# A change to a kernel

A Trainium2 kernel in raw Bass. Each change is traced through the code before it is run; then its result is given, and at the end why.

## The inputs

From the reference program:

~~~python
kernel_name = 'mk_flamingo_gated_d2_seqx_r8_0cca89'
~~~

The reference program's inputs, by name, type and shape:

~~~text
x: float32 [2, 512, 128]
ctx_1024: float32 [2, 32, 128]
mask_Bx1xSxS2_bk1: bool [2, 1, 512, 32]
g_xattn: float32 [2]
g_ffn: float32 [2]
L0_xattn_Wq: float32 [128, 128]
L0_xattn_bq: float32 [128]
L0_xattn_Wk: float32 [128, 128]
L0_xattn_bk: float32 [128]
L0_xattn_Wv: float32 [128, 128]
L0_xattn_bv: float32 [128]
L0_xattn_Wo: float32 [128, 128]
L0_xattn_bo: float32 [128]
L0_ffn_gamma1: float32 [128]
L0_ffn_Wq: float32 [128, 128]
L0_ffn_bq: float32 [128]
L0_ffn_Wdown: float32 [128, 64]
L0_ffn_bdown: float32 [64]
L0_ffn_Wup: float32 [64, 256]
L0_ffn_bup: float32 [256]
L0_ffn_Wo: float32 [128, 128]
L0_ffn_bo: float32 [128]
L0_ffn_gamma2: float32 [128]
L0_ffn_Wg: float32 [128, 8]
L0_ffn_bg: float32 [8]
L0_ffn_We: float32 [8, 128, 128]
L1_xattn_Wq: float32 [128, 128]
L1_xattn_bq: float32 [128]
L1_xattn_Wk: float32 [128, 128]
L1_xattn_bk: float32 [128]
L1_xattn_Wv: float32 [128, 128]
L1_xattn_bv: float32 [128]
L1_xattn_Wo: float32 [128, 128]
L1_xattn_bo: float32 [128]
L1_ffn_Wr: float32 [128, 64]
L1_ffn_br: float32 [64]
L1_ffn_Wup: float32 [64, 128, 32]
L1_ffn_bup: float32 [64, 32]
L1_ffn_Wgate: float32 [64, 128, 32]
L1_ffn_bgate: float32 [64, 32]
L1_ffn_Wdown: float32 [64, 32, 128]
L1_ffn_bdown: float32 [64, 128]
~~~

## The kernel

This version passes the check below. Parts that the changes do not touch are left out, as marked.

~~~python
from contextlib import ExitStack
import concourse.bass as bass
from concourse import mybir
ALU = mybir.AluOpType
ACT = mybir.ActivationFunctionType
AX = mybir.AxisListType
F32 = mybir.dt.float32
F32R = mybir.dt.float32r
U8 = mybir.dt.uint8
def at_least(eng, sem, value):
    if value > 0:
        eng.wait_ge(sem, value)
class Steps:
    def __init__(self, eng, sem):
        self.eng, self.sem, self.n = eng, sem, 0
    def mark(self, ins):
        ins.then_inc(self.sem, 1)
        self.n += 1
        return self.n
    def wait(self, n=None):
        self.eng.wait_ge(self.sem, self.n if n is None else n)
def gated_layers(nc, a, out):
    B, S, D = a["x"].shape
# ... lines 24 to 26 left out
    T = B * S
    P = 128
    NT = T // P
    TB = S // P
    L = a["L0_ffn_Wdown"].shape[1]
    E0 = a["L0_ffn_We"].shape[0]
    E1, _, EH = a["L1_ffn_Wup"].shape
    G = 64
    NG = T // G
    BUDGET = NG * 16
    NC = E1 * EH // P
# ... lines 38 to 41 left out
    SC = float(HD) ** -0.5
    HALF = T // 2
    GH = HALF // G
    assert P == D and B == 2 and HALF == S == 512 and 2 * E1 == P and H * C == 512
    with ExitStack() as ctx:
        def sb(name, shape, dt=F32):
            return ctx.enter_context(nc.sbuf_tensor(name, shape, dt))
        def bank(name):
            return ctx.enter_context(nc.psum_tensor(name, [P, 512], F32))
        def sem(name):
            return ctx.enter_context(nc.semaphore(name))
        def before(name, shape, dt=F32):
# ... lines 54 to 60 left out
        brow = sb("brow", [P, 8 * D + E0 + E1])
# ... lines 62 to 71 left out
        wr = sb("wr", [P, E1])
        w_up_gate = sb("w_up_gate", [P, 2, E1, EH])
        wup, wgate = w_up_gate[:, 0], w_up_gate[:, 1]
        wdn = sb("wdn", [P, NC, D])
        bdn = sb("bdn", [P, 2, D])
        bug_in = sb("bug_in", [2 * NC, P])
        bug = sb("bug", [P, 2, NC])
        ident = sb("ident", [P, P])
        row0 = sb("row0", [P, P])
        headmask = sb("headmask", [P, H])
        jmask = sb("jmask", [P, CH])
        eps = sb("eps", [P, 3])
        neg = sb("neg", [P, 1])
# ... lines 85 to 95 stand in the diff
        hg_high = sb("hg_high", [P, NC // 2, T])
        assert 2 * 2 * H * H * HD == NC // 2 * T
        hg_low = sb("hg_low", [P, NC // 2, T])
        early = hg_low[:, :, :].rearrange("p c t -> p (c t)")
        def hidden_values(c, b):
            return (hg_low, hg_high)[c // (NC // 2)][:, c % (NC // 2), b * HALF:(b + 1) * HALF]
        taken = [0]
        def shared(*dims):
            n = 1
            for d in dims:
                n *= d
            part = early[:, taken[0]:taken[0] + n]
# ... lines 108 to 110 left out
            return part.rearrange(f"p ({' '.join(names)}) -> p {' '.join(names)}", **dict(zip(names, dims)))
# ... lines 112 to 115 left out
        w_in = [shared(4, D) for _ in (0, 1)]
        kblk = [shared(B, H, C) for _ in (0, 1)]
# ... lines 118 to 156 left out
        grec = sb("grec", [P, NT])
        rmx = sb("rmx", [P, NT])
        rex = sb("rex", [P, 2, E1])
        rsum = sb("rsum", [P, NT])
        rrec = sb("rrec", [P, NT])
        rsc = sb("rsc", [P, TB, 2, E1])
        rT = sb("rT", [P, HALF])
        sorts = sb("sorts", [P, 2, HALF])
        sort = [sorts[:, i, :] for i in (0, 1)]
        gs = sb("gs", [P, GH])
# ... lines 167 to 173 stand in the diff
        cum = sb("cum", [P, HALF])
        eq = sb("eq", [P, HALF])
        fs = sb("fs", [P, HALF])
        silu = sb("silu", [P, 4, HALF])
        e = (e0, silu[:, 0:2, :])
        eT = (eT0, silu[:, 2:4, :])
        gsb = sb("gsb", [P, 3, HALF])
        FLAGS = 6
        larger = gsb[:, :, :].rearrange("p a t -> p (a t)").bitcast(mybir.dt.bfloat16).rearrange("p (k t) -> p k t", k=FLAGS)
        split_scores = sb("split_scores", [P, 2, HALF], F32R)
        fsr = sb("fsr", [P, 2, HALF], F32R)
        hgate = allgs[:, :].rearrange("p (e d) -> p e d", e=E0)
# ... lines 186 to 189 left out
        diag = fT[:, :].rearrange("p (c q) -> p c q", c=GH)
        res = allgs[:, :].rearrange("p (t d) -> p t d", t=NT)
        pTA, pTB, pS0, pS1, pE0, pE1, pO, pW = [bank(n) for n in ("pTA", "pTB", "pS0", "pS1", "pE0", "pE1", "pO", "pW")]
        pS, pE = (pS0, pS1), (pE0, pE1)
        BC = (pS0, pS1, pTA, pTB)
# ... lines 195 to 251 left out
        rT_done = sem("rT_done")
        den_ps = sem("den_ps")
        up_ps = sem("up_ps")
        gate_ps = sem("gate_ps")
        silu_done = sem("silu_done")
        hg_done = sem("hg_done")
        rT_low = sem("rT_low")
        compared = sem("compared")
        counted = sem("counted")
        mask_done = sem("mask_done")
# ... lines 262 to 267 stand in the diff
        h_done = sem("h_done")
        down_used = sem("down_used")
        res_done = sem("res_done")
        BO0, BOF, BO1, BV0, BV1, BQKV = (i * D for i in range(6))
        BG = BQKV + 3 * D
        BR = BG + E0
        ORDER = {
            "tensor": """
                AY0 SV0 AQ0 SU0+1 AY1 AS0 AQ1+1 AY2 AS1 SU2 AT0 AQ2 SU4 AV0 SU5 AY3 AS2 AO0 AT1 AP0 AQ3 AV1 AT2 AO1+1 AP1
# ... lines 277 to 309 left out
        SPARE = {(word[:2], int(word[2:])): int(n) for word, _, n in ORDER["tensor"] if n}
        ORDER = {engine: [(word[:2], int(word[2:])) for word, _, _ in words] for engine, words in ORDER.items()}
        IN_BANK = {"TA": "AY AQ BY CY CQ DY", "TB": "SU AO BO BT CO", "S": "AS BK CS DL",
                   "E": "AT BX BZ CT", "O": "AV BM CV", "W": "SV AP BP BL CP"}
        place, use, uses = {}, {}, {}
        for group, steps_in in IN_BANK.items():
            names = ("S0", "S1") if group == "S" else (group,)
            for k, step in enumerate(s for s in ORDER["tensor"] if s[0] in steps_in.split()):
# ... lines 318 to 322 left out
        bank_of = dict(score_bank, TA=pTA, TB=pTB, E=pE0, O=pO, W=pW)
        spare_values = ones[:, 0:256].bitcast(mybir.dt.bfloat16)
# ... lines 325 to 332 left out
        UNITS = [(c, b) for c in range(NC) for b in range(2)]
        SORT = []
        k = 2
        while k <= HALF:
# ... lines 337 to 342 left out
        MERGE = [(HALF, HALF // 2), (HALF, HALF // 4), (HALF, HALF // 8)]
        assert MERGE[-1][1] == G
        block = ctx.enter_context(nc.Block())
        @block.sync
        def _(sp):
# ... lines 348 to 378 left out
            for i, w in enumerate(("bup", "bgate")):
                sp.dma_start(bug_in[i * NC:(i + 1) * NC, :],
                             a["L1_ffn_" + w].rearrange("(c j) h -> c (j h)", j=EC)).then_inc(ld_bug, 16)
            for name, at, n in (("L0_ffn_bq", BQKV, D), ("L0_ffn_bo", BOF, D), ("L0_ffn_bg", BG, E0),
                                ("L1_xattn_bo", BO1, D), ("L1_ffn_br", BR, E1)):
                sp.dma_start(brow[0:1, at:at + n], row(name)).then_inc(ld_rows[2], 16)
# ... lines 385 to 391 left out
            for b in range(2):
                sp.dma_start(bdn[b * E1:(b + 1) * E1, b, :], a["L1_ffn_bdown"]).then_inc(ld_up, 16)
# ... lines 394 to 399 left out
        def _(pool):
            steps = Steps(pool, pool_steps)
            def mask_from(tile, value, *selects):
                steps.mark(nc.gpsimd.memset(tile, value))
                for op, fill, base, pattern, mult in selects:
                    steps.wait()
                    steps.mark(nc.gpsimd.affine_select(out=tile, in_=tile, compare_op=op, fill=fill, base=base,
                                                       pattern=pattern, channel_multiplier=mult))
            mask_from(ident[:, :], 0.0, (ALU.not_equal, 1.0, 0, [[-1, P]], 1))
            steps.wait()
            nc.gpsimd.memset(neg[:, :], -1e9).then_inc(consts, 1)
            mask_from(row0[:, :], 0.0, (ALU.not_equal, 1.0, 0, [[0, P]], 1))
            mask_from(jmask[:, :], 1.0, (ALU.is_ge, 0.0, 0, [[-C, CH]], 1),
                      (ALU.is_ge, 0.0, C - 1, [[C, CH]], -1))
            mask_from(headmask[:, :], 1.0, (ALU.is_ge, 0.0, 0, [[-HD, H]], 1),
                      (ALU.is_ge, 0.0, HD - 1, [[HD, H]], -1))
            steps.wait()
            nc.gpsimd.memset(ones[:, :], 1.0).then_inc(consts, 1)
            def block_keys(l):
                pool.wait_ge(kT_done[l], 1)
                for b in range(B):
                    nc.gpsimd.tensor_tensor(
                        kblk[l][:, b, :, :],
                        kT[l][:, b * C:(b + 1) * C].unsqueeze(1).to_broadcast([P, H, C]),
                        headmask[:, :].unsqueeze(2).to_broadcast([P, H, C]), ALU.mult).then_inc(kblk_done, 1)
            block_keys(0)
            mask_from(swap[:, :], 0.0, (ALU.not_equal, 1.0, E1, [[-1, P]], 1), (ALU.not_equal, 1.0, -E1, [[-1, P]], 1))
            mask_from(samehalf[:, :].rearrange("p (b e) -> p b e", b=2), 1.0,
                      (ALU.is_ge, 0.0, 0, [[-E1, 2], [0, E1]], 1), (ALU.is_ge, 0.0, E1 - 1, [[E1, 2], [0, E1]], -1))
            mask_from(low2high[:, :].rearrange("p (b e) -> p b e", b=2), 1.0,
                      (ALU.is_ge, 0.0, E1 - 1, [[0, 2], [0, E1]], -1), (ALU.is_ge, 0.0, -1, [[1, 2], [0, E1]], 0))
            mask_from(upto[:, :], 1.0, (ALU.is_ge, 0.0, 0, [[1, P]], -1))
            steps.wait()
# ... lines 433 to 441 stand in the diff
                pool.wait_ge(ld_ffn0, 16 * 10)
                nc.gpsimd.tensor_scalar(wqkv[:, 0:D], fq_in[:, :], gam[:, 0:1], None, ALU.mult).then_inc(scaled0, 1)
                nc.gpsimd.tensor_scalar(wg[:, :], wg[:, :], gam[:, 1:2], None, ALU.mult).then_inc(scaled0, 1)
                we2 = we[:, :, :].rearrange("p e f -> p (e f)")
                pool.wait_ge(tg_done, 1)
                nc.gpsimd.tensor_scalar(we2, we2, gam[:, 1:2], tg[:, 2:3], ALU.mult, ALU.mult).then_inc(scaled0, 1)
            def normalise_b(t):
                pool.wait_ge(rstd_done[1], t + 1)
                nc.gpsimd.tensor_scalar(yAB[:, t, :], x[:, t, :], mv[:, NT + t, 0:1], ustd[:, t:t + 1],
                                        ALU.subtract, ALU.mult).then_inc(yB_done, 1)
            def mul_qk(t):
# ... lines 453 to 456 left out
                nc.gpsimd.tensor_tensor(prod[:, t % 2, :].rearrange("p (h g d) -> p h g d", h=H, g=H),
                                        q.unsqueeze(2).to_broadcast([P, H, H, HD]),
                                        k.unsqueeze(1).to_broadcast([P, H, H, HD]), ALU.mult).then_inc(mulqk, 1)
            def mul_av(t):
# ... lines 461 to 464 left out
                nc.gpsimd.tensor_tensor(prov[:, t % 2, :].rearrange("p (h d g) -> p h d g", h=H, d=HD),
                                        w.unsqueeze(2).to_broadcast([P, H, HD, H]),
                                        v.unsqueeze(1).to_broadcast([P, H, HD, H]), ALU.mult).then_inc(mulav, 1)
            def normalise_c(t):
# ... lines 469 to 471 left out
                nc.gpsimd.tensor_scalar(yC[:, t % 2, :], x[:, t, :], mv[:, n, 0:1], rstd[:, n:n + 1],
                                        ALU.subtract, ALU.mult).then_inc(yC_done, 1)
            for step, t in ORDER["gpsimd"]:
                {"SC": scale_weights, "KB": lambda _: block_keys(1), "BN": normalise_b, "BQ": mul_qk, "BA": mul_av,
# ... lines 476 to 478 left out
            for part in range(2):
                steps.wait()
                ins = nc.gpsimd.affine_select(out=spread_of, in_=spread_of.bitcast(F32), compare_op=ALU.not_equal, fill=1.0,
                                              base=-E1 * part, pattern=[[-EC, NC], [-1, EC], [0, EH]], channel_multiplier=1)
                if part == 0:
# ... lines 484 to 486 left out
            nc.gpsimd.tensor_tensor(split_scores[:, 1, :], rT[:, :], split_scores[:, 0, :].bitcast(F32),
                                    ALU.subtract).then_inc(rT_low, 1)
            pool.wait_ge(mask_done, 1)
            pool.wait_ge(fs_done, 2)
            nc.gpsimd.tensor_tensor(fs[:, :], gt[:, :], rT[:, :], ALU.mult).then_inc(fs_whole, 1)
        @block.scalar
        def _(act):
# ... lines 494 to 496 left out
            for i, g in enumerate(("g_xattn", "g_ffn")):
# ... lines 498 to 502 left out
            for name, at in (("L0_xattn_bv", BV0), ("L0_xattn_bo", BO0)):
                act.dma_start(brow[0:1, at:at + D], a[name].rearrange("(a n) -> a n", a=1)).then_inc(ld_rows[0], 16)
# ... lines 505 to 507 left out
            def setup0():
                act.wait_ge(setup_ps, 3)
                nc.scalar.activation(wT[0][:, 0, :], pE[0][:, 0:D], ACT.Copy).then_inc(wT_done, 1)
                nc.scalar.activation(wT[0][:, 2:4, :].rearrange("p i n -> p (i n)"), pE[0][:, D:3 * D],
                                     ACT.Copy).then_inc(wT_done, 1)
# ... lines 513 to 515 left out
            def weights_ready(k):
                in_bank(act, "SU", k)
                if k == 0:
                    nc.scalar.activation(wT[1][:, 0:3, :].rearrange("p i n -> p (i n)"), pTB[:, P:P + 3 * D],
                                         ACT.Copy).then_inc(emptied["TB"], 1)
                elif k == 1:
                    steps.mark(nc.scalar.activation(wT[1][:, 3, :], pTB[:, P:2 * P], ACT.Copy))
                    act.wait_ge(ld_b[1], 32)
                    steps.mark(nc.scalar.mul(bqs[:, 1:2], bcol[:, 2:3], SC))
                    nc.scalar.activation(bug[:, :, :].rearrange("p i c -> p (i c)"), pTB[:, 2 * P:2 * P + 2 * NC],
                                         ACT.Copy).then_inc(emptied["TB"], 1)
                elif k == 2:
                    nc.scalar.activation(kT[1][:, :], pTB[:, P:P + B * C], ACT.Identity, bias=bcol[:, 3:4]).then_inc(kT_done[1], 1)
                    nc.scalar.activation(wdT[:, :], pTB[0:L, 2 * P:2 * P + D], ACT.Copy).then_inc(emptied["TB"], 1)
                elif k == 4:
                    kv = pTB[:, P:P + 2 * D].rearrange("p (g k d) -> p k g d", g=H, k=2)
                    steps.mark(nc.scalar.activation(wqkv[:, D:2 * D].rearrange("p (g d) -> p g d", g=H), kv[:, 0], ACT.Copy,
                                                    scale=gam[:, 0:1]))
                    nc.scalar.activation(wqkv[:, 2 * D:3 * D].rearrange("p (d g) -> p g d", g=H), kv[:, 1], ACT.Copy,
                                         scale=gam[:, 0:1]).then_inc(emptied["TB"], 1)
            def rstd_of(stage, t):
                n = stage * NT + t
                act.wait_ge(stats[stage], t + 1)
                logs = steps.mark(nc.scalar.activation(lnv[:, n:n + 1], mv[:, n, 1:2], ACT.Ln, bias=eps[:, 0:1]))
                steps.wait(logs)
                nc.scalar.activation(rstd[:, n:n + 1], lnv[:, n:n + 1], ACT.Exp, scale=-0.5).then_inc(rstd_done[stage], 1)
            def scales_b(t):
# ... lines 543 to 547 left out
                nc.scalar.activation(ustd[:, t:t + 1], lnu[:, t:t + 1], ACT.Exp, scale=-0.5).then_inc(rstd_done[1], 1)
# ... lines 549 to 551 left out
                nc.scalar.activation(ratio[:, t:t + 1], lnu[:, t:t + 1], ACT.Exp, bias=half_ln[:, t:t + 1],
                                     scale=0.5).then_inc(ratio_done, 1)
            def copy_yT(stage, t):
# ... lines 555 to 561 left out
                nc.scalar.activation(dst, pTA[:, 0:P], ACT.Copy).then_inc(emptied["TA"], 1)
            def copy_q(l, t):
                in_bank(act, ("AQ", "CQ")[l], t)
                in_bank(act, ("AS", "CS")[l], t - 2)
                nc.scalar.activation(qT[:, l, t % 2, :], pTA[:, 256:256 + P], ACT.Identity,
                                     bias=bqs[:, l:l + 1], scale=SC).then_inc(emptied["TA"], 1)
# ... lines 568 to 570 left out
            def copy_eT(l, t):
                in_bank(act, ("AT", "CT")[l], t)
                in_bank(act, ("AV", "CV")[l], t - 2)
                nc.scalar.activation(eT[l][:, t % 2, :], pE0[:, :], ACT.Copy).then_inc(emptied["E"], 1)
            def copy_oT(stage, t):
                in_bank(act, "ABC"[stage] + "O", t)
                in_bank(act, "ABC"[stage] + "P", t - 2)
                nc.scalar.activation(oT[:, stage, t % 2, :], pTB[:, 0:P], ACT.Copy).then_inc(emptied["TB"], 1)
            def copy_qkv(t):
                in_bank(act, "BK", t)
                at_least(act, mulav, t - 3)
                nc.scalar.activation(qkv[:, t % 4, :], score_bank[place["BK", t]][:, 0:3 * D],
                                     ACT.Copy).then_inc(emptied[place["BK", t]], 1)
            def head_exponentials(t):
# ... lines 585 to 587 left out
                nc.scalar.activation(eB[:, t % 2, :], sB[:, t % 2, :], ACT.Exp, scale=SC).then_inc(eB_done, 1)
            def normalise_h2(t):
                act.wait_ge(xp_copied, t + 1)
                steps.mark(nc.scalar.activation(sq[:, :], xp[:, t % 2, :], ACT.Square, accum_out=ssq[:, t:t + 1]))
                steps.wait()
                steps.mark(nc.scalar.activation(lns[:, t:t + 1], ssq[:, t:t + 1], ACT.Ln, bias=eps[:, 2:3], scale=1.0 / D))
                steps.wait()
                steps.mark(nc.scalar.activation(rms[:, t:t + 1], lns[:, t:t + 1], ACT.Exp, scale=-0.5))
                steps.wait()
                in_bank(act, "BT", t - 2)
                nc.scalar.activation(h2[:, t % 2, :], xp[:, t % 2, :], ACT.Copy, scale=rms[:, t:t + 1]).then_inc(h2_done, 1)
            def copy_h2T(t):
                in_bank(act, "BT", t)
                in_bank(act, "BL", t - 1)
                nc.scalar.activation(h2T[:, :], pTB[:, P:2 * P], ACT.Copy).then_inc(emptied["TB"], 1)
            def gate_exponentials(t):
                act.wait_ge(gmx_done, t + 1)
                nc.scalar.activation(gex[:, t % 2, :], pW[:, 256:256 + E0], ACT.Exp, bias=gmx[:, t:t + 1],
                                     accum_out=gsum[:, t:t + 1]).then_inc(emptied["W"], 1)
            def gate_inputs(half, t):
                read_out(act, "BL", t)
                in_bank(act, ("BX", "BZ")[half], t - 1)
                for k in range(half * E0 // 2, (half + 1) * E0 // 2):
                    ins = nc.scalar.activation(hgate[:, k, :], h2[:, t % 2, :], ACT.Copy, scale=gex[:, t % 2, k:k + 1])
                ins.then_inc(hgate_done[half], 1)
            def copy_hgT(half, t):
                in_bank(act, ("BX", "BZ")[half], t)
                in_bank(act, "BM", t - 1)
                nc.scalar.activation(hgateT[:, half * 512:(half + 1) * 512], pE0[:, :], ACT.Copy).then_inc(emptied["E"], 1)
            def router_exponentials(t):
                act.wait_ge(rmx_done, t + 1)
                at_least(act, rsc_done, t - 1)
                nc.scalar.activation(rex[:, t % 2, :], score_bank[place["DL", t]][:, 0:E1], ACT.Exp, bias=rmx[:, t:t + 1],
                                     accum_out=rsum[:, t:t + 1]).then_inc(emptied[place["DL", t]], 1)
            def rest_of_rstd(_):
# ... lines 623 to 634 left out
                 "BH": normalise_h2, "BT": copy_h2T, "BL": gate_exponentials,
                 "BF": lambda t: gate_inputs(0, t), "BG": lambda t: gate_inputs(1, t),
                 "BX": lambda t: copy_hgT(0, t), "BZ": lambda t: copy_hgT(1, t), "BM": lambda t: rstd_of(2, t),
                 "CY": lambda t: copy_yT(2, t), "CQ": lambda t: copy_q(1, t), "CS": lambda t: exponentials(1, t),
                 "CT": lambda t: copy_eT(1, t), "CO": lambda t: copy_oT(2, t), "CP": lambda t: rstd_of(3, t),
                 "DY": lambda t: copy_yT(3, t), "DL": router_exponentials}[step](t)
            act.wait_ge(rT_ps, 1)
            nc.scalar.activation(rT[:, :], pTB[:, :], ACT.Copy).then_inc(rT_done, 1)
            nc.scalar.activation(split_scores[:, 0, :], pTB[:, :], ACT.Copy).then_inc(rT_done, 1)
            for u, (c, b) in enumerate(UNITS):
# ... lines 645 to 653 stand in the diff
            transpose = nc.tensor.transpose
            def bias(dst, row):
                mm(dst, row0[:, :], row, start=True, stop=False)
            def values(l, b, dst):
                at = (BV0, BV1)[l]
                bias(dst, brow[:, at:at + D])
                return mm(dst, ctx4[:, b, :, :].rearrange("p j k -> p (j k)"), wT[l][:, 2, :], start=False, stop=True)
            pe.wait_ge(consts, 1)
            pe.wait_ge(ld_ctx, 16)
            transpose(pO[:, 0:B * C], ctx_in[:, :], ident[0:B * C, 0:B * C]).then_inc(setup_ps, 1)
            pe.wait_ge(ld_w[0][0], 16)
            transpose(pE1[:, 0:D], w_in[0][:, 1, :], ident[:, :]).then_inc(setup_ps, 1)
# ... lines 666 to 668 left out
            for k, i in enumerate((0, 2, 3)):
                m = transpose(pE0[:, k * D:(k + 1) * D], w_in[0][:, i, :], ident[:, :])
            m.then_inc(setup_ps, 1)
            mm(pTA[:, 0:B * C], wT[0][:, 1, :], ctxT[:, :]).then_inc(setup_ps, 1)
            def keep_busy(step, t):
                if (step, t) in SPARE:
                    bank_free(pe, step, t)
                    for _ in range(SPARE[step, t]):
                        mm(bank_of[place[step, t]][:, :], spare_values[:, 0:P], spare_values)
            def values0(_):
# ... lines 679 to 681 left out
                values(0, 0, pW[:, 0:D])
                values(0, 1, pW[:, D:2 * D]).then_inc(filled["W"], 1)
            def weights_ready(k):
                bank_free(pe, "SU", k)
                if k == 0:
                    pe.wait_ge(ld_w[1][0], 16)
                    pe.wait_ge(ld_w[1][1], 48)
                    for i in range(3):
                        m = transpose(pTB[:, P + i * D:P + (i + 1) * D], w_in[1][:, i, :], ident[:, :])
                elif k == 1:
                    pe.wait_ge(ld_bug, 32)
                    transpose(pTB[:, P:2 * P], w_in[1][:, 3, :], ident[:, :])
                    m = transpose(pTB[:, 2 * P:2 * P + 2 * NC], bug_in[:, :], ident[0:2 * NC, 0:2 * NC])
                elif k == 2:
                    read_out(pe, "SU", 0)
                    pe.wait_ge(ld_ffn0, 16 * 10)
                    mm(pTB[:, P:P + B * C], wT[1][:, 1, :], ctxT[:, :])
                    m = transpose(pTB[0:L, 2 * P:2 * P + D], fdown_in[:, :], ident[:, :])
                elif k == 3:
                    read_out(pe, "SU", 0)
                    pe.wait_ge(ld_rows[1], 16)
                    values(1, 0, pTB[:, P:P + D])
                    m = values(1, 1, pTB[:, P + D:P + 2 * D])
                elif k == 4:
                    read_out(pe, "SU", 2)
                    m = mm(pTB[:, P:P + 2 * D], wdT[:, :], fup_in[:, :])
                elif k == 5:
                    pe.wait_ge(ld_ffn0, 16 * 10)
                    m = mm(pTB[0:1, P:P + 2 * D], bdown_col[:, :], fup_in[:, :])
                m.then_inc(filled["TB"], 1)
            def transpose_y(stage, t):
# ... lines 713 to 717 left out
                transpose(pTA[:, 0:P], src, ident[:, :]).then_inc(filled["TA"], 1)
            def queries(l, t):
# ... lines 720 to 728 left out
                mm(pTA[:, 256:256 + P], wT[l][:, 0, :], yT[:, 2 * l, t % 2, :]).then_inc(filled["TA"], 1)
            def scores(l, t):
# ... lines 731 to 734 left out
                mm(score_bank[place[s + "S", t]][:, :], qT[:, l, t % 2, :],
                   kblk[l][:, b, :, :].rearrange("p h k -> p (h k)")).then_inc(filled[place[s + "S", t]], 1)
            def transpose_e(l, t):
# ... lines 738 to 741 left out
                for c in range(HC):
                    m = transpose(pE0[:, c * P:(c + 1) * P], e[l][:, t % 2, c * P:(c + 1) * P], ident[:, :])
                m.then_inc(filled["E"], 1)
            def attend(l, t):
# ... lines 746 to 751 left out
                for c in range(HC):
                    m = mm(pO[:, c * w9:(c + 1) * w9], eT[l][:, t % 2, c * P:(c + 1) * P],
                           vblk[l][:, b, c, :, :].rearrange("p j d -> p (j d)"))
                m.then_inc(filled["O"], 1)
            def transpose_o(stage, t):
# ... lines 757 to 761 left out
                transpose(pTB[:, 0:P], o[:, stage, t % 2, :], ident[:, :]).then_inc(filled["TB"], 1)
            def project_o(stage, t):
# ... lines 764 to 767 left out
                at = (BO0, BOF, BO1)[stage]
                w = (wT[0][:, 3, :], fo[:, :], wT[1][:, 3, :])[stage]
                bias(pW[:, 0:D], brow[:, at:at + D])
                read_out(pe, step + "O", t)
                mm(pW[:, 0:D], oT[:, stage, t % 2, :], w, start=False, stop=True).then_inc(filled["W"], 1)
            def heads_qkv(t):
                bank = score_bank[place["BK", t]]
# ... lines 775 to 778 left out
                bias(bank[:, 0:3 * D], brow[:, BQKV:BQKV + 3 * D])
# ... lines 780 to 783 left out
                mm(bank[:, 0:3 * D], yT[:, 1, t % 2, :], wqkv[:, :], start=False, stop=True).then_inc(filled[place["BK", t]], 1)
            def transpose_h2(t):
                pe.wait_ge(h2_done, t + 1)
                bank_free(pe, "BT", t)
                transpose(pTB[:, P:2 * P], h2[:, t % 2, :], ident[:, :]).then_inc(filled["TB"], 1)
            def gate_logits(t):
                bank_free(pe, "BL", t)
                bias(pW[:, 256:256 + E0], brow[:, BG:BG + E0])
                read_out(pe, "BT", t)
                mm(pW[:, 256:256 + E0], h2T[:, :], wg[:, :], start=False, stop=True).then_inc(filled["W"], 1)
            def transpose_gated(half, t):
                pe.wait_ge(hgate_done[half], t + 1)
                bank_free(pe, ("BX", "BZ")[half], t)
                for k in range(E0 // 2):
                    m = transpose(pE0[:, k * P:(k + 1) * P], hgate[:, half * E0 // 2 + k, :], ident[:, :])
                m.then_inc(filled["E"], 1)
            def experts(t):
# ... lines 801 to 803 left out
                for k in range(E0):
                    m = mm(pO[:, P:2 * P], hgateT[:, k * P:(k + 1) * P], we[:, k, :], start=k == 0, stop=k == E0 - 1)
                m.then_inc(filled["O"], 1)
            def router(t):
                bank = score_bank[place["DL", t]]
                bank_free(pe, "DL", t)
                bias(bank[:, 0:E1], brow[:, BR:BR + E1])
# ... lines 811 to 813 left out
                mm(bank[:, 0:E1], yTD[:, t * P:(t + 1) * P], wr[:, :], start=False, stop=True).then_inc(filled[place["DL", t]], 1)
# ... lines 815 to 827 left out
            def transpose_scores():
                pe.wait_ge(rsc_done, NT)
                for j in range(TB):
                    m = transpose(pTB[:, j * P:(j + 1) * P], rsc[:, j, :, :].rearrange("p b e -> p (b e)"), ident[:, :])
                m.then_inc(rT_ps, 1)
            def hidden_product(dst, c, which, b):
                weights = (wup, wgate)[which][:, c * EC:(c + 1) * EC, :].rearrange("p j h -> p (j h)")
                return mm(dst, weights, yTD[:, b * HALF:(b + 1) * HALF])
            pe.wait_ge(ld_up, 16 * 5)
            for name, count in uses.items():
                pe.wait_ge(emptied[name], count)
            pe.wait_ge(oB_done, NT)
            pe.wait_ge(xp_copied, NT)
            pe.wait_ge(xp_done, NT)
            for u, (c, b) in enumerate(UNITS):
                at_least(pe, silu_done, u - 1)
                hidden_product(pS[b][:, :], c, 0, b).then_inc(up_ps, 1)
                if u == 0:
# ... lines 846 to 856 stand in the diff
                for k in range(TB):
                    c = f // GH * TB + k
# ... lines 859 to 882 stand in the diff
                if c == 0:
                    pe.wait_ge(fs_done, 2 * (b + 1))
                mm(BC[u % 4][:, :], sel[:, c, :], fsr[:, b, :]).then_inc(bc_ps, 1)
            for u in range(4):
                spread(u)
            for u, (c, b) in enumerate(TAIL):
                if u + 4 < len(TAIL):
                    spread(u + 4)
                if u == 5:
                    pe.wait_ge(fs_whole, 1)
                    for j in range(TB):
                        m = mm(pO[:, 2 * j:2 * j + 2], fs[:, j * P:(j + 1) * P], halfcol[:, :])
                    m.then_inc(den_ps, 1)
                pe.wait_ge(h_done, u + 1)
                for j in range(TB):
                    tokens = slice(j * P, (j + 1) * P)
                    if c == NC - 1:
                        mm(pE[b][:, tokens], fs[:, tokens], bdn[:, b, :], start=False, stop=False)
                    m = mm(pE[b][:, tokens], hidden_values(c, b)[:, tokens], wdn[:, c, :],
# ... lines 902 to 904 left out
        def _(dve):
# ... lines 906 to 908 left out
            for k, val in enumerate((1e-5, 1e-11, 1e-6)):
                v.memset(eps[:, k:k + 1], val).then_inc(eps_set, 1)
            v.memset(bdn[E1:P, 0, :], 0.0).then_inc(bdn_zero, 1)
            v.memset(bdn[0:E1, 1, :], 0.0).then_inc(bdn_zero, 1)
            def masked_values(l, b, src):
                vv = src.rearrange("p (c j d) -> p c j d", c=HC, j=CH)
                v.tensor_copy(vblk[l][:, b, :, :, HD], jmask[:, :].unsqueeze(1).to_broadcast([P, HC, CH]))
                v.tensor_tensor(vblk[l][:, b, :, :, 0:HD], vv,
                                jmask[:, :].unsqueeze(1).unsqueeze(3).to_broadcast([P, HC, CH, HD]),
                                ALU.mult).then_inc(vblk_done, 1)
            def setup0():
                dve.wait_ge(setup_ps, 1)
                v.tensor_copy(ctxT[:, :], pO[:, 0:B * C]).then_inc(ctx_done, 1)
                v.tensor_copy(ctx4[:, :, :, :], pO[:, 0:B * C].rearrange("p (b k) -> p b k", b=B).unsqueeze(2)
                              .to_broadcast([P, B, CH, C])).then_inc(ctx_done, 1)
                dve.wait_ge(setup_ps, 2)
                v.tensor_copy(wT[0][:, 1, :], pE[1][:, 0:D]).then_inc(wk_done, 1)
            def weights_ready(k):
                in_bank(dve, "SU", k)
                if k == 3:
                    for b in range(B):
                        masked_values(1, b, pTB[:, P + b * D:P + (b + 1) * D])
                    dve.wait_ge(vblk_done, 4)
                    v.memset(scale3[:, 0, 0:1], 0.0).then_inc(emptied["TB"], 1)
                elif k == 5:
                    kvp = pTB[0:1, P:P + 2 * D].rearrange("p (g k d) -> p k g d", g=H, k=2)
                    kvb = bup_row[:, :].rearrange("p (g k d) -> p k g d", g=H, k=2)
                    dve.wait_ge(ld_ffn0, 16 * 10)
                    steps.mark(v.tensor_tensor(brow[0:1, BQKV + D:BQKV + 2 * D].rearrange("p (g d) -> p g d", g=H),
                                               kvp[:, 0], kvb[:, 0], ALU.add))
                    steps.wait()
                    v.tensor_tensor(brow[0:1, BQKV + 2 * D:BQKV + 3 * D].rearrange("p (d g) -> p g d", g=H),
                                    kvp[:, 1], kvb[:, 1], ALU.add).then_inc(emptied["TB"], 1)
            def values0(_):
                dve.wait_ge(consts, 2)
                in_bank(dve, "SV", 0)
                for b in range(B):
                    masked_values(0, b, pW[:, b * D:(b + 1) * D])
# ... lines 947 to 949 left out
            def statistics(stage, *tiles):
# ... lines 951 to 953 left out
                for k, t in enumerate(tiles):
                    steps.wait(first + k)
                    v.bn_aggr(mv[:, stage * NT + t, :], st6[:, stage * NT + t, :]).then_inc(stats[stage], 1)
            def normalise(stage, t):
# ... lines 958 to 962 left out
                v.tensor_scalar(dst, x[:, t, :], mv[:, n, 0:1], rstd[:, n:n + 1],
                                ALU.subtract, ALU.mult).then_inc((yA_done, None, None, yD_done)[stage], 1)
            def rest_of_statistics(_):
                dve.wait_ge(ld_x[1], 16)
                statistics(0, *range(TB, NT))
            def rest_of_normalise(_):
                for t in range(TB, NT):
                    normalise(0, t)
            def shifted_scores(l, t):
                s = "AC"[l]
                bank = place[s + "S", t]
                s3 = score_bank[bank][:, :].rearrange("p (h k) -> p h k", h=H)
                in_bank(dve, s + "S", t)
                if l == 1:
                    if t == 0:
                        dve.wait_ge(ld_mask, 16)
                    steps.mark(v.copy_predicated(s3, maskt[:, t, :].unsqueeze(1).to_broadcast([P, H, C]),
# ... lines 980 to 984 left out
                v.tensor_tensor(e[l][:, t % 2, :].rearrange("p (h k) -> p h k", h=H), s3,
                                mx[:, 2 * l, t % 2, :].unsqueeze(2).to_broadcast([P, H, C]),
                                ALU.subtract).then_inc(emptied[bank], 1)
            def attended(l, t):
# ... lines 989 to 999 left out
                v.tensor_tensor(o[:, stage, t % 2, :].rearrange("p (h d) -> p h d", h=H), o9[:, :, 0:HD],
                                rec[:, stage, t % 2, :].unsqueeze(2).to_broadcast([P, H, HD]),
                                ALU.mult).then_inc(emptied["O"], 1)
            def attention_added(l, t):
                s = "AC"[l]
                in_bank(dve, s + "P", t)
                v.scalar_tensor_tensor(out=x[:, t, :], in0=pW[:, 0:D], scalar=tg[:, l:l + 1], in1=x[:, t, :],
                                       op0=ALU.mult, op1=ALU.add).then_inc(emptied["W"], 1)
                read_out(dve, s + "P", t)
                statistics(2 * l + 1, t)
            def head_scores(t):
                dve.wait_ge(mulqk, t + 1)
                at_least(dve, sB_done, t)
                v.tensor_reduce(score_ps, prod[:, t % 2, :].rearrange("p (s d) -> p s d", d=HD),
                                AX.X, ALU.add).then_inc(redqk, 1)
# ... lines 1015 to 1022 left out
            def head_sums(t):
                dve.wait_ge(eB_done, t + 1)
                v.tensor_reduce(den[:, 1, t % 2, :], eB[:, t % 2, :].rearrange("p (h g) -> p h g", h=H),
                                AX.X, ALU.add).then_inc(sumB, 1)
# ... lines 1027 to 1029 left out
            def head_values(t):
                dve.wait_ge(mulav, t + 1)
                at_least(dve, oB_done, t)
                v.tensor_reduce(oraw, prov[:, t % 2, :].rearrange("p (s g) -> p s g", g=H),
                                AX.X, ALU.add).then_inc(redav, 1)
# ... lines 1035 to 1037 left out
                v.tensor_tensor(o[:, 1, t % 2, :].rearrange("p (h d) -> p h d", h=H),
                                oraw.rearrange("p (h d) -> p h d", h=H),
                                rec[:, 1, t % 2, :].unsqueeze(2).to_broadcast([P, H, HD]),
                                ALU.mult).then_inc(oB_done, 1)
            def heads_added(t):
# ... lines 1043 to 1047 left out
                v.scalar_tensor_tensor(out=xp_ps, in0=yAB[:, t, :], scalar=ratio[:, t:t + 1], in1=pW[:, 0:D],
                                       op0=ALU.mult, op1=ALU.add).then_inc(emptied["W"], 1)
# ... lines 1050 to 1052 left out
                v.scalar_tensor_tensor(out=x[:, t, :], in0=xp_ps, scalar=tg[:, 2:3], in1=x[:, t, :],
                                       op0=ALU.mult, op1=ALU.add).then_inc(xp_done, 1)
            def gate_maximum(t):
                in_bank(dve, "BL", t)
                v.tensor_reduce(gmx[:, t:t + 1], pW[:, 256:256 + E0], AX.X, ALU.max, negate=True).then_inc(gmx_done, 1)
            def experts_added(t):
# ... lines 1059 to 1063 left out
                v.scalar_tensor_tensor(out=x[:, t, :], in0=pO[:, P:2 * P], scalar=grec[:, t:t + 1], in1=x[:, t, :],
                                       op0=ALU.mult, op1=ALU.add).then_inc(emptied["O"], 1)
                read_out(dve, "BM", t)
                statistics(2, t)
            def router_maximum(t):
                in_bank(dve, "DL", t)
                v.tensor_reduce(rmx[:, t:t + 1], score_bank[place["DL", t]][:, 0:E1], AX.X, ALU.max,
                                negate=True).then_inc(rmx_done, 1)
            def router_scores(t):
# ... lines 1073 to 1075 left out
                v.tensor_scalar(rsc[:, t % TB, t // TB, :], rex[:, t % 2, :], rrec[:, t:t + 1], None,
                                ALU.mult).then_inc(rsc_done, 1)
# ... lines 1078 to 1082 left out
            v.tensor_scalar(kT[0][:, :], pTA[:, 0:B * C], bcol[:, 1:2], None, ALU.add).then_inc(kT_done[0], 1)
# ... lines 1084 to 1110 left out
            def hidden_units(first, last):
                for u in range(first, last):
                    c, b = UNITS[u]
                    dve.wait_ge(gate_ps, u + 1)
                    dve.wait_ge(silu_done, u + 1)
                    v.scalar_tensor_tensor(out=hidden_values(c, b), in0=pE[b][:, :], scalar=bug[:, 1, c:c + 1],
                                           in1=silu[:, u % 4, :], op0=ALU.add, op1=ALU.mult).then_inc(hg_done, 1)
            src = rT
            stage_no = 0
            units = 0
            for k, j in SORT:
# ... lines 1122 to 1124 left out
                due = max(0, min(len(UNITS), (stage_no - 2) * len(UNITS) // (len(SORT) - 2)))
# ... lines 1126 to 1128 left out
            lo, hi = slice(0, E1), slice(E1, P)
# ... lines 1130 to 1133 left out
            steps.mark(v.tensor_tensor(dst[lo, :], src[lo, :], other[lo, ::-1], ALU.max))
            steps.mark(v.tensor_tensor(dst[hi, :], src[hi, :], other[hi, ::-1], ALU.min))
            src = dst
            stage_no += 1
            steps.wait()
            for k, j in MERGE:
                exchange(src, sort[stage_no % 2], k, j)
                src = sort[stage_no % 2]
                stage_no += 1
                steps.wait()
# ... lines 1144 to 1158 stand in the diff
            dve.wait_ge(counted, 2 * GH)
            steps.mark(v.tensor_copy(count, pE0[:, 0:GH]))
            steps.wait()
# ... lines 1162 to 1200 stand in the diff
                of = slice(b * E1, (b + 1) * E1)
                for part in range(2):
                    v.tensor_tensor(fsr[part * E1:(part + 1) * E1, b, :], gt[of, :],
                                    split_scores[of, part, :].bitcast(F32), ALU.mult).then_inc(fs_done, 1)
            chosen_scores(0)
            dve.wait_ge(hg_done, len(UNITS))
            def results(b):
                dve.wait_ge(down_used, NC * (b + 1))
                for j in range(TB):
                    t = b * TB + j
                    v.scalar_tensor_tensor(out=res[:, t, :], in0=pE[b][:, j * P:(j + 1) * P],
                                           scalar=rden[:, b, j:j + 1], in1=x[:, t, :],
                                           op0=ALU.mult, op1=ALU.add).then_inc(res_done, 1)
            for u, (c, b) in enumerate(TAIL):
                dve.wait_ge(bc_ps, u + 1)
                part = hidden_values(c, b)
                v.tensor_tensor(part, BC[u % 4][:, :], part, ALU.mult).then_inc(h_done, 1)
                if u == 4:
                    chosen_scores(1)
                if u == 9:
                    dve.wait_ge(den_ps, 1)
                    steps.mark(v.tensor_scalar(rden[:, :, :], pO[:, 0:2 * TB].rearrange("p (j b) -> p b j", b=2),
                                               1e-6, None, ALU.add))
# ... lines 1224 to 1226 left out
                    steps.mark(v.tensor_scalar(rden[:, :, :], scale3[:, :, :], tg[:, 3:4], None, ALU.mult))
# ... lines 1228 to 1246 left out
~~~

## The check

Each version is built for the chip and then run in the instruction-level simulator with its race detector on. The run must end, and the outputs must be finite and agree with the reference within bounds. A version can fail by a data race, a semaphore race, a deadlock, NaN or inf, wrong values, a read of memory that it has not written, or a refusal by the build. The simulator fills memory that was never written with NaN and refuses most reads of bytes that still belong to an earlier tile.

## Change 1, to the kernel above

~~~diff
--- before.py
+++ after.py
@@ -85,11 +85,12 @@
         ones = sb("ones", [P, 512])
         swap = sb("swap", [P, P])
         pair = sb("pair", [P, P])
-        swap_high = sb("swap_high", [P, P])
+        pair_eq = sb("pair_eq", [P, P])
+        less = sb("less", [P, HALF])
         one_bf = sb("one_bf", [P, 1], mybir.dt.bfloat16)
-        samehalf = sb("samehalf", [P, P])
-        low2high = sb("low2high", [P, P])
-        upto = sb("upto", [P, P])
+        samehalf = sb("samehalf", [P, P], mybir.dt.bfloat16)
+        low2high = sb("low2high", [P, P], mybir.dt.bfloat16)
+        upto = sb("upto", [P, P], mybir.dt.bfloat16)
         sel = sb("sel", [P, NC, P], F32R)
         halfcol = sb("halfcol", [P, 2])
         products = before("products", [P, 2, 2, H * H * HD])
@@ -167,7 +168,7 @@
         gmin = sb("gmin", [P, GH])
         allgs = sb("allgs", [P, 2 * HALF])
         small = sb("small", [P, 16, GH])
-        lmax = sb("lmax", [1, 4])
+        tied = sb("tied", [P, 2, GH], mybir.dt.bfloat16)
         st2 = sb("st2", [P, 8])
         gt = sb("gt", [P, HALF])
         other = gt
@@ -262,6 +263,9 @@
         fs_whole = sem("fs_whole")
         pick_vec = sem("pick_vec")
         pick_ps = sem("pick_ps")
+        diag_done = sem("diag_done")
+        allgs_ps = sem("allgs_ps")
+        compared_thr = sem("compared_thr")
         allgs_done = sem("allgs_done")
         fs_done = sem("fs_done")
         bc_ps = sem("bc_ps")
@@ -433,9 +437,10 @@
             steps.mark(nc.gpsimd.tensor_tensor(upto[:, :], upto[:, :], samehalf[:, :], ALU.mult))
             steps.wait()
             steps.mark(nc.gpsimd.tensor_tensor(upto[:, :], upto[:, :], samehalf[:, :], ALU.subtract))
-            mask_from(pair[:, :], 0.0, (ALU.not_equal, 1.0, 0, [[-1, P]], 1), (ALU.not_equal, 1.0, E1, [[-1, P]], 1),
-                      (ALU.not_equal, 1.0, -E1, [[-1, P]], 1))
-            mask_from(swap_high[:, :], 0.0, (ALU.not_equal, 1.0, E1, [[-1, P]], 1))
+            mask_from(pair[:, :], 0.0, (ALU.not_equal, -0.5, 0, [[-1, P]], 1), (ALU.not_equal, -0.5, E1, [[-1, P]], 1),
+                      (ALU.not_equal, -0.5, -E1, [[-1, P]], 1))
+            mask_from(pair_eq[:, :], 0.0, (ALU.not_equal, -0.5, 0, [[-1, P]], 1), (ALU.not_equal, 0.5, E1, [[-1, P]], 1),
+                      (ALU.not_equal, -0.5, -E1, [[-1, P]], 1))
             nc.gpsimd.memset(one_bf[:, :], 1.0)
             mask_from(halfcol[:, :], 1.0, (ALU.is_ge, 0.0, 0, [[-E1, 2]], 1), (ALU.is_ge, 0.0, E1 - 1, [[E1, 2]], -1))
             def scale_weights(_):
@@ -645,9 +650,12 @@
                 act.wait_ge(up_ps, u + 1)
                 at_least(act, hg_done, u - 3)
                 nc.scalar.activation(silu[:, u % 4, :], pS[b][:, :], ACT.Silu, bias=bug[:, 0, c:c + 1]).then_inc(silu_done, 1)
-            for b in range(2):
-                act.wait_ge(pick_ps, b + 1)
-                nc.scalar.activation(allgs[:, b * HALF:(b + 1) * HALF], (pTA, pTB)[b][:, :], ACT.Copy).then_inc(allgs_done, 1)
+            for part, (bank, at, n) in enumerate(((pTA, 0, 256), (pW, 256, 256), (pTB, 512, 512))):
+                act.wait_ge(allgs_ps, part + 1)
+                nc.scalar.activation(allgs[:, at:at + n], bank[:, 0:n], ACT.Copy).then_inc(allgs_done, 1)
+            act.wait_ge(pick_vec, 4)
+            nc.scalar.activation(less[:, :], rT[:, :], ACT.Sign, bias=st2[:, 6:7], scale=-1.0,
+                                 accum_out=st2[:, 4:5]).then_inc(compared_thr, 1)
         @block.tensor
         def _(pe):
             mm = nc.tensor.matmul
@@ -846,11 +854,16 @@
                     transpose_scores()
                 at_least(pe, hg_done, u - 1)
                 hidden_product(pE[b][:, :], c, 1, b).then_inc(gate_ps, 1)
+            def keep_warm(n, columns=HALF):
+                for _ in range(n):
+                    mm(pS[0][:, 0:columns], spare_values[:, 0:P], spare_values[:, 0:columns])
+            pe.wait_ge(silu_done, len(UNITS))
+            keep_warm(30)
             pe.wait_ge(rT_done, 2)
             dg = diag.rearrange("p c q -> p (c q)")
-            for b in range(2):
-                pe.wait_ge(pick_vec, b + 1)
-                mm((pTA, pTB)[b][:, :], ones[:, 0:P], dg[:, b * HALF:(b + 1) * HALF]).then_inc(pick_ps, 1)
+            for part, (bank, at, n) in enumerate(((pTA, 0, 256), (pW, 256, 256), (pTB, 512, 512))):
+                pe.wait_ge(diag_done, part + 1)
+                mm(bank[:, 0:n], ones[:, 0:P], dg[:, at:at + n]).then_inc(allgs_ps, 1)
             pe.wait_ge(hg_done, len(UNITS))
             for f in range(2 * GH):
                 pe.wait_ge(compared, f + 1)
@@ -859,24 +872,29 @@
                     m = mm(pE0[:, c:c + 1], larger[:, f % FLAGS, k * P:(k + 1) * P], one_bf[:, :],
                            start=f == 0 and k == 0, stop=f == 2 * GH - 1 and k == TB - 1)
                 m.then_inc(counted, 1)
-            pe.wait_ge(pick_vec, 3)
-            transpose(pO[0:1, 0:P], st2[:, 0:1], ident[:, :]).then_inc(pick_ps, 1)
-            pe.wait_ge(pick_vec, 4)
-            mm(pO[:, 256:257], ones[0:1, 0:P], lmax[0:1, 0:1]).then_inc(pick_ps, 1)
-            pe.wait_ge(pick_vec, 5)
-            tie, incl = small[:, 2, :], small[:, 3, :]
+                keep_warm(1, 3 * P)
+            keep_warm(2)
+            pe.wait_ge(pick_vec, 1)
+            mm(pO[:, 0:P], ones[:, 0:P], eq[:, 0:P]).then_inc(pick_ps, 1)
+            keep_warm(2)
+            pe.wait_ge(pick_vec, 2)
+            tie, incl = tied[:, 0, :], tied[:, 1, :]
             mm(pW[:, 0:GH], upto[:, :], tie, start=True, stop=False)
             mm(pW[:, 0:GH], samehalf[:, :], incl, start=False, stop=False)
             mm(pW[:, 0:GH], low2high[:, :], incl[:, GH - 1:GH].to_broadcast([P, GH]), start=False, stop=True).then_inc(pick_ps, 1)
-            pe.wait_ge(pick_vec, 6)
-            mm(pO[:, 0:2], swap[:, :], st2[:, 2:4]).then_inc(pick_ps, 1)
-            pe.wait_ge(pick_vec, 7)
+            keep_warm(4)
+            pe.wait_ge(pick_vec, 3)
+            mm(pO[:, 256:258], swap[:, :], st2[:, 2:4]).then_inc(pick_ps, 1)
+            keep_warm(6)
+            pe.wait_ge(pick_vec, 5)
+            pe.wait_ge(compared_thr, 1)
             mm(pW[:, 0:1], pair[:, :], st2[:, 4:5], start=True, stop=False)
-            mm(pW[:, 0:1], swap_high[:, :], st2[:, 5:6], start=False, stop=True).then_inc(pick_ps, 1)
+            mm(pW[:, 0:1], pair_eq[:, :], st2[:, 5:6], start=False, stop=True).then_inc(pick_ps, 1)
+            keep_warm(15)
             pe.wait_ge(silu_done, len(UNITS))
             pe.wait_ge(hg_done, len(UNITS))
             pe.wait_ge(sel_done, 1)
-            pe.wait_ge(allgs_done, 2)
+            pe.wait_ge(allgs_done, 3)
             def spread(u):
                 c, b = TAIL[u]
                 at_least(pe, h_done, u - 3)
@@ -1144,15 +1162,16 @@
             groups = src[:, :].rearrange("p (c g) -> p c g", g=G)
             steps.mark(v.tensor_reduce(gs[:, :], groups, AX.X, ALU.add))
             steps.wait()
-            for b in range(2):
-                c = slice(b * TB, (b + 1) * TB)
-                v.tensor_tensor(diag[:, c, :], gs[:, c].unsqueeze(2).to_broadcast([P, TB, P]),
-                                ident[:, :].unsqueeze(1).to_broadcast([P, TB, P]), ALU.mult).then_inc(pick_vec, 1)
+            for c in (slice(0, 2), slice(2, 4), slice(4, 8)):
+                n = c.stop - c.start
+                v.tensor_tensor(diag[:, c, :], gs[:, c].unsqueeze(2).to_broadcast([P, n, P]),
+                                ident[:, :].unsqueeze(1).to_broadcast([P, n, P]), ALU.mult).then_inc(diag_done, 1)
             steps.mark(v.tensor_reduce(gmin[:, :], groups, AX.X, ALU.min))
-            count, cand, tie, incl, key, unpicked, gsel = (small[:, k, :] for k in range(7))
+            count, cand, key, unpicked, gsel = (small[:, k, :] for k in range(5))
+            tie, incl = tied[:, 0, :], tied[:, 1, :]
             for f in range(2 * GH):
                 b, c = divmod(f, GH)
-                dve.wait_ge(allgs_done, b + 1)
+                dve.wait_ge(allgs_done, b + 2)
                 at_least(dve, counted, f - FLAGS + 1)
                 v.tensor_scalar(larger[:, f % FLAGS, :], allgs[:, b * HALF:(b + 1) * HALF], gs[:, c:c + 1], None,
                                 ALU.is_lt).then_inc(compared, 1)
@@ -1162,39 +1181,43 @@
             steps.mark(v.scalar_tensor_tensor(out=cand, in0=count, scalar=float(BUDGET), in1=count,
                                               op0=ALU.is_lt, op1=ALU.mult))
             steps.wait()
-            v.tensor_reduce(st2[:, 0:1], cand, AX.X, ALU.max).then_inc(pick_vec, 1)
+            steps.mark(v.tensor_reduce(st2[:, 0:1], cand, AX.X, ALU.max))
+            steps.wait()
+            v.tensor_scalar(eq[:, 0:P], ident[:, :], st2[:, 0:1], None, ALU.mult).then_inc(pick_vec, 1)
+            dve.wait_ge(pick_ps, 1)
+            steps.mark(v.tensor_reduce(st2[:, 1:2], pO[:, 0:P], AX.X, ALU.max))
+            steps.wait()
+            steps.mark(v.tensor_scalar(tie, count, st2[:, 1:2], None, ALU.is_equal))
+            steps.wait()
+            v.tensor_tensor_scan(incl, ones[:, 0:GH], tie, 0.0, ALU.mult, ALU.add).then_inc(pick_vec, 1)
+            dve.wait_ge(pick_ps, 2)
+            steps.mark(v.scalar_tensor_tensor(out=key, in0=pW[:, 0:GH], scalar=-1.0, in1=tie, op0=ALU.add, op1=ALU.mult))
+            steps.wait()
+            steps.mark(v.tensor_tensor(key, key, count, ALU.add))
+            steps.wait()
+            steps.mark(v.tensor_scalar(unpicked, key, float(BUDGET), None, ALU.is_ge, ALU.add, accum_out=st2[:, 3:4]))
+            steps.wait()
+            steps.mark(v.scalar_tensor_tensor(out=gsel, in0=unpicked, scalar=2.0, in1=gmin[:, :], op0=ALU.mult, op1=ALU.max))
+            steps.wait()
+            v.tensor_reduce(st2[:, 2:3], gsel, AX.X, ALU.min).then_inc(pick_vec, 1)
             dve.wait_ge(pick_ps, 3)
-            v.tensor_reduce(lmax[0:1, 0:1], pO[0:1, 0:P], AX.X, ALU.max).then_inc(pick_vec, 1)
+            thr, room, need = st2[:, 6:7], st2[:, 7:8], st2[:, 1:2]
+            v.tensor_tensor(thr, pO[:, 256:257], st2[:, 2:3], ALU.min).then_inc(pick_vec, 1)
+            dve.wait_ge(pick_vec, 4)
+            v.tensor_scalar(eq[:, :], rT[:, :], thr, None, ALU.is_equal, ALU.add, accum_out=st2[:, 5:6]).then_inc(pick_vec, 1)
+            steps.mark(v.tensor_scalar(room, pO[:, 257:258], st2[:, 3:4], -float(G), ALU.add, ALU.mult))
+            dve.wait_ge(pick_vec, 5)
+            steps.wait()
+            steps.mark(v.tensor_tensor_scan(cum[:, :], ones[:, :], eq[:, :], -float(NG * G) + HALF, ALU.mult, ALU.add))
             dve.wait_ge(pick_ps, 4)
-            steps.mark(v.tensor_scalar(tie, count, pO[:, 256:257], None, ALU.is_equal))
-            steps.wait()
-            v.tensor_tensor_scan(incl, ones[:, 0:GH], tie, 0.0, ALU.mult, ALU.add).then_inc(pick_vec, 1)
-            dve.wait_ge(pick_ps, 5)
-            steps.mark(v.scalar_tensor_tensor(out=key, in0=pW[:, 0:GH], scalar=-1.0, in1=tie, op0=ALU.add, op1=ALU.mult))
-            steps.wait()
-            steps.mark(v.tensor_tensor(key, key, count, ALU.add))
-            steps.wait()
-            steps.mark(v.tensor_scalar(unpicked, key, float(BUDGET), None, ALU.is_ge, ALU.add, accum_out=st2[:, 3:4]))
-            steps.wait()
-            steps.mark(v.scalar_tensor_tensor(out=gsel, in0=unpicked, scalar=2.0, in1=gmin[:, :], op0=ALU.mult, op1=ALU.max))
-            steps.wait()
-            v.tensor_reduce(st2[:, 2:3], gsel, AX.X, ALU.min).then_inc(pick_vec, 1)
-            dve.wait_ge(pick_ps, 6)
-            thr, room, need = st2[:, 6:7], st2[:, 7:8], st2[:, 1:2]
-            steps.mark(v.tensor_tensor(thr, pO[:, 0:1], st2[:, 2:3], ALU.min))
-            steps.mark(v.tensor_scalar(room, pO[:, 1:2], st2[:, 3:4], -float(G), ALU.add, ALU.mult))
-            steps.wait()
-            steps.mark(v.tensor_scalar(eq[:, :], rT[:, :], thr, None, ALU.is_equal, ALU.add, accum_out=st2[:, 5:6]))
-            v.tensor_scalar(gt[:, :], rT[:, :], thr, None, ALU.is_gt, ALU.add, accum_out=st2[:, 4:5]).then_inc(pick_vec, 1)
-            steps.wait()
-            steps.mark(v.tensor_tensor_scan(cum[:, :], ones[:, :], eq[:, :], -float(NG * G), ALU.mult, ALU.add))
-            dve.wait_ge(pick_ps, 7)
             steps.mark(v.tensor_tensor(need, room, pW[:, 0:1], ALU.subtract))
             steps.wait()
             steps.mark(v.scalar_tensor_tensor(out=eq[:, :], in0=cum[:, :], scalar=need, in1=eq[:, :],
                                               op0=ALU.is_le, op1=ALU.mult))
             steps.wait()
-            v.tensor_tensor(gt[:, :], gt[:, :], eq[:, :], ALU.add).then_inc(mask_done, 1)
+            dve.wait_ge(compared_thr, 1)
+            v.scalar_tensor_tensor(out=gt[:, :], in0=less[:, :], scalar=-1.0, in1=eq[:, :], op0=ALU.mult,
+                                   op1=ALU.max).then_inc(mask_done, 1)
             dve.wait_ge(mask_done, 1)
             dve.wait_ge(rT_low, 1)
             def chosen_scores(b):
~~~

### Trace

1. The diff, hunk by hunk.
 - Allocation: `swap_high` goes; `pair_eq` [P,P] F32 and `less` [P,512] F32 arrive; `samehalf`, `low2high` and `upto` become bf16.
 - `lmax` goes; `tied` [P,2,8] bf16 arrives.
 - Semaphores `diag_done`, `allgs_ps` and `compared_thr` are added.
 - Pool: `pair` is filled with -0.5; `pair_eq` with -0.5, +0.5, -0.5.
 - Scalar: three copies into `allgs` from pTA, pW, pTB, then a `Sign` into `less` with a sum in `st2[:,4:5]`.
 - Tensor: `keep_warm` into pS0, three diag products, a new broadcast through pO, bf16 tie products, swap result at pO[256:258], and `pair`/`pair_eq` into pW[0:1].
 - Vector: three diag parts, the renumbered `pick_vec`/`pick_ps` chain, and the mask formed from `less`.

2. Space. Per partition: +2048 (`less`), +512 -512 (`pair_eq` for `swap_high`), -768 (three masks at half width), +32 -16. Growth is 1296 bytes. The total cannot be formed because many allocations are left out.

3. Do the diag parts cover `allgs`? T=1024, G=64, GH=8. Slices 0:2, 2:4, 4:8 of 128 columns give 0:256, 256:512, 512:1024. The products read `dg[:, at:at+n]` with (0,256), (256,256), (512,512), and the copies write the same ranges. Each output fits one 2 KiB bank. `dve.wait_ge(allgs_done, b + 2)` wants 2 for columns 0:512 and 3 for 512:1024. f=0 gives b=0, wait 2; f=7 the same; f=8 and f=15 wait 3. The counts match.

4. Are pTA, pW and pTB free then? PE waits `emptied[name]` at its full count for every bank in `uses`, pTA, pW and pTB among them, before the hidden units. pTB later receives the transposed scores; both scalar reads end by `rT_done` 2, which PE waits before the diag products. pW is rewritten for the ties after `pick_vec` 2, and the vector engine reaches that only after `allgs_done` 3. pTA and pTB are rewritten by `spread` after `pe.wait_ge(allgs_done, 3)`. All ordered.

5. Can `keep_warm` hit a live bank? It writes only `pS[0]`. The last readers are the Silu instructions, closed by `pe.wait_ge(silu_done, len(UNITS))` just before `keep_warm(30)`. Nothing reads pS0 until `spread(0)`, on the same queue; the Trainium skill says matmuls start and complete in program order. The open accumulation group in pE0 is in another bank, so a start in pS0 does not clear its bits. The operand is `ones[:,0:256]` bitcast to 512 bf16 columns; 512 and 384 fit.

6. Does the earlier `silu_done` wait close a cycle? Silu of unit u needs `hg_done` u-3, and that needs vector work. PE has already issued all up and gate products. The vector hidden units must all be issued before its compare loop: in the passing code PE stood on `hg_done` at `len(UNITS)` before any `counted`. The printed lines from `groups` to that loop hold no hidden unit, so they precede the diag writes. The vector engine's next wait on this path is `allgs_done`. No cycle.

7. `pick_vec` by hand. Vector increments: 1 for `eq[:,0:P]`, 2 for `incl`, 3 for `st2[:,2:3]`, 4 for `thr`, 5 for full `eq`. PE waits 1, 2, 3, 5; scalar waits 4; vector waits 4 and 5. `pick_ps`: 1 broadcast, 2 ties, 3 swap, 4 pair; vector waits 1, 2, 3, 4. Each semaphore has one incrementing engine, and no left-over waiter appears: the scalar waits on `pick_ps` were replaced. `diag_done` and `allgs_ps` reach 3, `compared_thr` reaches 1, matching their waits.

8. The broadcast. `eq[:,0:P]` is `ident` times `st2[:,0:1]`; `ones` transposed times it puts candidate m in column m on every partition, and the maximum over pO[0:128] is the global maximum. One nonzero term per sum keeps the counts exact. `eq` is overwritten only after `pick_ps` 3, beyond PE's read. The pO[256:258] write follows `pick_vec` 3, beyond the vector read of pO[0:128]. The `den` product in pO waits `fs_whole`.

9. bf16 ties. Mask values are 0, 1, -1 and counts reach 8, all exact in bf16. Both operands of the three products are bf16, and PSUM holds fp32. Does the builder accept a scan whose output is bf16? The scan writes SBUF, its values are exact, and the Trainium skill gives the Vector engine fp32 compute. The skill does not say whether a builder check covers this scan; this stays as the remaining risk.

10. Who writes `pair_eq` before PE reads it? Pool does, marked in `steps`. The `halfcol` mask that follows runs `steps.wait()` before its select, so all earlier marks have landed before later Pool work, which includes the normalised tiles that feed PE. The unmarked `one_bf` memset is unchanged.

11. The `Sign` instruction computes sign(thr - rT): 1 below, 0 equal, -1 above. The subtraction is one fused operation, so equality gives exactly zero. Its bias `st2[:,6:7]` is ready at `pick_vec` 4. Is the scalar engine's own earlier write of `rT` ordered? The vector sort consumed `rT` before `pick_vec` could reach 4, so the chain passes through another engine. `st2[:,4:5]` has no vector writer now; PE reads it after `compared_thr` 1, and `st2[:,5:6]` after `pick_vec` 5.

12. Arithmetic. Per half, above = (512 - E - S)/2, with S the sign sum. Over both halves, above = 512 - ΣE/2 - ΣS/2. `pair` at -0.5 for p=j, j=p+64, j=p-64 yields -ΣS/2 everywhere. `pair_eq` for a low output: -0.5 own, -0.5 from high (j=p-64), so -ΣE/2. For a high output: -0.5 own, +0.5 from low (j=p+64), so -ΣE/2 + E_low, what `swap_high` added. The missing 512 in `need` appears as `+ HALF` in the scan start: -1024 + 512. With above=300, no unpicked group and a low half, `need` = 0-(300-512) = 212, and cum = -512+r, so r ≤ 724 = 1024-300. The halves sum to integers because ΣS+ΣE is even. Correct.

13. The final mask: max(-less, eq) gives 1 above, kept `eq` at equality, and max(-1, 0)=0 below. The old 0/1 mask is reproduced. `dve.wait_ge(compared_thr, 1)` guards `less`. `gt` is first written here since its use as `other`, whose marked writes and reads are covered by the `steps.wait()` calls that follow them.

14. Same-engine vector reads: `room` is marked before `steps.wait()`; `cum` and `need` before the next one; `thr` is covered by the wait on `pick_vec` 4, full `eq` by 5. `need` reuses `st2[:,1:2]`, whose tie read was waited on. `room` reads pO[:,257:258] while PE may write pW, another bank.

15. New local names (`bank`, `at`, `n`) shadow only the allocation helper inside the engine functions; the printed nested functions that use these names bind their own. `small` needs 5 of 16 rows.

16. Weighing: no unordered access, miscount or algebra slip was found. The riskiest new access is the scalar engine's `less` and `st2[:,4:5]`, read by two engines. It is closed by `pe.wait_ge(compared_thr, 1)` and `dve.wait_ge(compared_thr, 1)`. What remains is a build check on the bf16 scan and 1296 bytes of space. The forecast is a pass.

Verdict before the run: it passes the check (chance of passing: 84 in 100).

### Result

The version passed the check. It also gave the right result on a Trainium2 chip.

## Why change 1 passed

A near version failed with a data race:

~~~text
PsumBankConflict: PSUM bank conflict (core 0): Activation READ(pTA) and the earlier PE WRITE(pTA) both use PSUM bank 0, partitions 0-31, and nothing orders them: the earlier instruction is PE instruction #671 and engine Activation is only synchronized with PE instructions through #670.
Prior Instruction I-2456 :  PE Matmult wait:S[diag_done]>=2 out=[dt.float32@pTA_set+256:[[512, 128], [1, 256]]] in=[dt.float32@fT_set+256:[[1024, 128], [1, 256]], dt.float32@ones_set:[[512, 128], [1, 128]]] start_tensor_calc=True stop_tensor_calc=True tile_size=(128, 128) tile_position=(0, 0)  update:S[allgs_ps]++1
[cut]
~~~

From that version to this one:

~~~diff
--- before.py
+++ after.py
@@ -651,8 +651,7 @@
                 at_least(act, hg_done, u - 3)
                 nc.scalar.activation(silu[:, u % 4, :], pS[b][:, :], ACT.Silu, bias=bug[:, 0, c:c + 1]).then_inc(silu_done, 1)
-            for part, (at, n) in enumerate(((0, 256), (256, 256), (512, 512))):
+            for part, (bank, at, n) in enumerate(((pTA, 0, 256), (pW, 256, 256), (pTB, 512, 512))):
                 act.wait_ge(allgs_ps, part + 1)
-                nc.scalar.activation(allgs[:, at:at + n], (pTA, pTB)[at // HALF][:, at % HALF:at % HALF + n],
-                                     ACT.Copy).then_inc(allgs_done, 1)
+                nc.scalar.activation(allgs[:, at:at + n], bank[:, 0:n], ACT.Copy).then_inc(allgs_done, 1)
             act.wait_ge(pick_vec, 4)
             nc.scalar.activation(less[:, :], rT[:, :], ACT.Sign, bias=st2[:, 6:7], scale=-1.0,
@@ -863,7 +862,7 @@
             pe.wait_ge(rT_done, 2)
             dg = diag.rearrange("p c q -> p (c q)")
-            for part, (at, n) in enumerate(((0, 256), (256, 256), (512, 512))):
+            for part, (bank, at, n) in enumerate(((pTA, 0, 256), (pW, 256, 256), (pTB, 512, 512))):
                 pe.wait_ge(diag_done, part + 1)
-                mm((pTA, pTB)[at // HALF][:, at % HALF:at % HALF + n], ones[:, 0:P], dg[:, at:at + n]).then_inc(allgs_ps, 1)
+                mm(bank[:, 0:n], ones[:, 0:P], dg[:, at:at + n]).then_inc(allgs_ps, 1)
             pe.wait_ge(hg_done, len(UNITS))
             for f in range(2 * GH):
@@ -1209,4 +1208,5 @@
             steps.mark(v.tensor_scalar(room, pO[:, 257:258], st2[:, 3:4], -float(G), ALU.add, ALU.mult))
             dve.wait_ge(pick_vec, 5)
+            steps.wait()
             steps.mark(v.tensor_tensor_scan(cum[:, :], ones[:, :], eq[:, :], -float(NG * G) + HALF, ALU.mult, ALU.add))
             dve.wait_ge(pick_ps, 4)
~~~

The easiest place to break is the three-part loop that fills `allgs`. After product 0, PE waits only on `diag_done`, which the vector engine raises. Nothing makes PE wait for the scalar engine's copy of that product. `act.wait_ge(allgs_ps, part + 1)` orders a copy after its own product, but not against the next one.

The passing loop therefore gives each part its own bank, `((pTA, 0, 256), (pW, 256, 256), (pTB, 512, 512))`, in both the PE and the scalar code. Copy 0 can read pTA while product 1 writes pW. The diff also adds a `steps.wait()` before the scan. The message does not concern it: it makes the vector engine wait for its write of `room`, which `need` reads later and which no other printed wait covers.

The near version picked `(pTA, pTB)[at // HALF]`, so parts 0 and 1 were both in pTA, at columns 0 and 256. The message names that pair: the Activation READ(pTA), ordered only through PE instruction #670, against #671, I-2456, which waits `S[diag_done]>=2` and writes `pTA_set+256`. The columns are disjoint, yet the bank is the same.

The deciding rule is in the message and in the Trainium skill's PSUM page: two engines on one bank and quadrant must be ordered, whatever the columns. The older kernel also had one product and one copy per bank, pTA then pTB, which protected it.

The trace in hindsight. The forecast was right. Steps 3 and 4 carry the deciding ground: step 3 lists the parts and step 4 the bank reuse. Neither asks whether product 1 may run during copy 0, the question on which the near version was stopped; "All ordered" covers only earlier and later users of pTA, pW and pTB. Step 12 recounts correctly: `need` 212 and r up to 724. The doubts left open, the builder's view of the bf16 scan in step 9 and the 1296 bytes of growth in step 2, are settled by the pass. Step 6 infers from the older PE wait where the left-out vector hidden units lie.

To carry over. When a product is split into parts that one engine writes and another copies out without a wait back, check that no two parts share a PSUM bank and quadrant; disjoint columns of one bank are not enough.
